# A change to a kernel

A Trainium2 kernel in raw Bass. Each change is traced through the code before it is run; then its result is given, and at the end why.

## The inputs

From the reference program:

~~~python
kernel_name = 'mk_macaron_d2_jaxref_r4_e5dcd2'
~~~

The reference program's inputs, by name, type and shape:

~~~text
L0_attn_x: float32 [4, 1024, 256]
L0_attn_Wq: float32 [256, 256]
L0_attn_Wk: float32 [256, 256]
L0_attn_Wv: float32 [256, 256]
L0_ffn_w_gate: float32 [16, 256]
L0_ffn_w1_e: float32 [16, 128, 256]
L0_ffn_w3_e: float32 [16, 128, 256]
L0_ffn_w2_e: float32 [16, 256, 128]
L0_ffn_w1_s: float32 [256, 256]
L0_ffn_w3_s: float32 [256, 256]
L0_ffn_w2_s: float32 [256, 256]
L1_attn_Wq: float32 [256, 256]
L1_attn_Wk: float32 [256, 256]
L1_attn_Wv: float32 [256, 256]
L1_attn_Wo: float32 [256, 256]
L1_attn_rel: float32 [16, 129]
L1_attn_ln_gamma: float32 [256]
L1_attn_ln_beta: float32 [256]
L1_ffn_weight: float32 [256, 256]
L1_ffn_bias: float32 [256]
~~~

## The kernel

This version passes the check below. Parts that the changes do not touch are left out, as marked.

~~~python
import numpy as np
import concourse.bass as bass
from concourse import mybir
from contextlib import ExitStack
F32 = mybir.dt.float32
F32R = mybir.dt.float32r
BF16 = mybir.dt.bfloat16
U32 = mybir.dt.uint32
ALU = mybir.AluOpType
ACT = mybir.ActivationFunctionType
AXIS = mybir.AxisListType
P = 128
BATCH, SEQ, D = 4, 1024, 256
KD = D // P
BT = SEQ // P
NT = BATCH * BT
CT = 4
CH = CT * P
NCH = NT // CT
CB = SEQ // CH
E, F = 16, 128
# ... lines 22 to 24 left out
HEADS, DH, REL = 16, 16, 128
HG = 4
NHG = HEADS // HG
HP = HG - 1
MQ = 32
BLK, FP6_MAX = 32, 7.5
LN_EPS = 1e-5
BANK = 512
MASKED = -1e30
LOWEST = -3e38
SLOTS = [(0, 0), (0, 1), (0, 2), (1, 0), (1, 1), (2, 0)]
RUNS = [(0, 3), (3, 2), (5, 1)]
KS_ROWS = DH * len(SLOTS)
MROWS = 3
# ... lines 39 to 43 left out
        self.handle, self.step, self.base, self.total = handle, step, 0, 0
# ... lines 45 to 47 left out
    def up(self):
        self.total += self.step
        return self.handle, self.step
# ... lines 51 to 55 left out
    def __call__(self, name, step=1):
# ... lines 57 to 59 left out
    def dma(self, name):
        return self(name, 16)
# ... lines 62 to 68 left out
    def bank(self, use):
        return self.banks[self.place[use] % len(self.banks)]
# ... lines 71 to 77 left out
def macaron(nc, x_d, wg_d, w13_d, w2_d, aq_d, ak_d, av_d, fw_d, fb_d, lq_d, lk_d, lv_d, lo_d,
            rel_d, gamma_d, beta_d, out_d):
    ctx = ExitStack()
    pe, act, dve, pool, sp = nc.tensor, nc.scalar, nc.vector, nc.gpsimd, nc.sync
    uid = [0]
    def sb(stack, name, shape, dt=F32):
        uid[0] += 1
        return stack.enter_context(nc.sbuf_tensor(f"{name}_{uid[0]}", shape, dt))
# ... lines 86 to 92 left out
    with ctx:
        S = Signals(nc, ctx)
        psum = ctx.enter_context(nc.psum_tensor("psum", [P, 8, BANK], F32))
        X = sb(ctx, "x", [P, NT, D])
        ident = sb(ctx, "ident", [P, P])
        identb = sb(ctx, "identb", [P, P], BF16)
# ... lines 99 to 103 left out
        def then(ins):
            ins.then_inc(*chain.up())
            dve.wait_ge(*chain.now())
# ... lines 107 to 163 left out
                self.before = sb(stack, "before", [P, P], BF16)
                self.ones = sb(stack, "ones", [P, P], BF16)
# ... lines 166 to 168 left out
                self.one = sb(stack, "one", [P, NC])
# ... lines 170 to 313 left out
                slot = sb(st, "slot", [P, NT], U32)
# ... lines 315 to 803 left out
            def project(b):
                for c in range(CB):
                    bc = b * CB + c
                    yield [("norm", bc)]
                    for k in range(KD):
                        yield [("turn", KD * bc + k)]
                    if bc == 0:
                        yield [("weights", 0)]
                    for o in range(2 * KD):
                        yield [("qk", 2 * KD * bc + o)]
                    for t2 in range(CT // 2):
                        yield [("v", 2 * bc + t2)]
# ... lines 816 to 834 left out
        def attention_wide():
# ... lines 836 to 857 left out
            with ExitStack() as st:
# ... lines 859 to 869 left out
                def qk_of(i):
                    bc, o = divmod(i, 2 * KD)
                    b, c = divmod(bc, CB)
                    w, dst, scale = ((wq, qt[b % 2], D ** -0.5), (wk, kt[b % 2], 1.0))[o // KD]
                    return b, slice(c * CH, (c + 1) * CH), w, dst, o % KD, scale
# ... lines 875 to 888 left out
                def on_act():
                    act_root(EVERY, 1)
                    for kind, i in order:
# ... lines 892 to 902 left out
                        elif kind == "qk":
# ... lines 904 to 907 left out
                            act.activation(dst[0][:, o, ch], of((kind, i)).bank((kind, i)), ACT.Copy,
                                           scale=scale).then_inc(*p_hi.up())
                        elif kind == "v":
                            b, t2, dst = v_of(i)
# ... lines 912 to 926 left out
                def on_dve():
                    dve_variance(EVERY)
                    dve_rsqrt(EVERY, 1, rstd)
                    for kind, i in order:
# ... lines 931 to 939 left out
                        elif kind == "qk":
                            b, ch, w, dst, o, scale = qk_of(i)
# ... lines 942 to 946 left out
                        elif kind == "v":
                            b, t2, dst = v_of(i)
# ... lines 949 to 966 left out
                        elif kind == "value" and i[1] == 1:
# ... lines 968 to 971 left out
                            dst = X[:, n, :]
# ... lines 973 to 985 left out
                def on_pe():
                    for kind, i in order:
# ... lines 988 to 997 left out
                        elif kind == "qk":
                            b, ch, w, dst, o, scale = qk_of(i)
# ... lines 1000 to 1005 left out
                        elif kind == "v":
                            b, t2, dst = v_of(i)
# ... lines 1008 to 1014 left out
                        elif kind == "score":
                            n, c = i
                            b, t = divmod(n, BT)
                            pair = sc_pair[n % 2]
# ... lines 1019 to 1037 left out
                        elif kind == "value":
                            n, half = i
# ... lines 1040 to 1055 left out
        TILES, WIDTH = 2, 6
        NPAIR = NT // TILES
        def linear_order(final, beside):
# ... lines 1059 to 1070 left out
            def pair(c):
# ... lines 1072 to 1089 left out
            while waiting or active:
# ... lines 1091 to 1095 left out
                for g in active:
                    step = next(g, None)
# ... lines 1098 to 1103 left out
        def linear(final, tables=None):
# ... lines 1105 to 1109 left out
            turned, xt_hi, xt_lo, lin, lin_x = (S(x) for x in ("turned", "xt_hi", "xt_lo", "lin", "lin_x"))
# ... lines 1111 to 1118 left out
            with ExitStack() as st:
                wraw = sb(st, "wraw", [P, KD, D])
                wt = split(st, "wt", [P, KD, D])
                bias, ones = sb(st, "bias", [1, D]), sb(st, "ones", [1, P])
# ... lines 1123 to 1127 left out
                            sb(st, s, [P, NB, BLK])[:, :, :] for s in ("scaled", "power", "even", "odd", "shift"))
# ... lines 1129 to 1136 left out
                rows = lambda a: a[:, :].rearrange("p (n k) -> p n k", n=TILES)
# ... lines 1138 to 1192 left out
                def on_dve():
                    dve_variance(EVERY)
                    dve_rsqrt(EVERY, 1, rstd)
                    for kind, c in order:
# ... lines 1197 to 1243 left out
                            dve.tensor_tensor(flat(q.xt[1]), ring.bank(("turn", c)), flat(q.xt[0]).bitcast(F32),
                                              ALU.subtract).then_inc(*xt_lo.up())
                        elif kind == "sum":
                            dve.wait_ge(*lin(c + 1))
                            dst = flat(X[:, c * TILES:(c + 1) * TILES, :])
# ... lines 1249 to 1298 left out
        class HeadTables:
# ... lines 1300 to 1303 left out
                self.band = sb(stack, "band", [P, 3, NHG, HP, 2 * P], BF16)
                self.band_dve = sb(stack, "band_dve", [P, NHG, 2 * P])
                self.band_q = sb(stack, "band_q", [P, HEADS, 2 * P], BF16)
# ... lines 1307 to 1313 left out
                self.far = sb(stack, "far", [HEADS, 1])
# ... lines 1315 to 1370 left out
            def on_pool(self, kind, i, ring):
                line, far = self.line, self.far
# ... lines 1373 to 1391 left out
                elif kind == "part" and i[1] < 2:
                    hp, part = i
# ... lines 1394 to 1398 left out
            def on_act(self, kind, i, ring):
                if kind == "w_split":
                    view = self.stage[i % 2][:, :].rearrange("p (k o) -> p k o", k=KD)
                    act.wait_ge(*self.staged(i))
                    act.activation(self.qkv[i][0][:, :, :], view, ACT.Copy).then_inc(*self.t_hi.up())
                elif kind == "flip":
                    act.wait_ge(*self.flipped(i + 1))
                    act.activation(flat(self.full), ring.bank((kind, i)), ACT.Copy).then_inc(*self.fulled.up())
                elif kind == "part":
                    hp, part = i
# ... lines 1409 to 1414 left out
                    else:
                        act.wait_ge(*self.left_ok(2 * hp + part))
                    act.activation(self.band[:, part, g, h0:h0 + n, :], now[:, 0:n, :],
                                   ACT.Copy).then_inc(*self.part_ok.up())
                    if part == 1:
                        act.wait_ge(*self.flip_turned(hp + 1))
                        act.activation(flat(self.band_q[:, 2 * hp:2 * hp + 2, :]),
                                       ring.bank(("flip_turn", hp)), ACT.Copy).then_inc(*self.band_q_ok.up())
            def on_pe(self, kind, i, clear):
# ... lines 1424 to 1430 left out
                elif kind == "flip_turn":
                    bank = clear((kind, i))
                    pe.wait_ge(*self.fulled(i + 1))
                    for h in range(2):
                        for j in range(2):
                            c0 = h * 2 * P + (1 - j) * P
                            ins = pe.transpose(bank[:, c0:c0 + P], self.full[:, h, j * P:(j + 1) * P], ident[:, :])
                    ins.then_inc(*self.flip_turned.up())
        CELLS = [(0, 0), (0, 1), (1, 0), (4, 1), (1, 1), (2, 0), (5, 1), (2, 1), (3, 0), (6, 1), (3, 1), (7, 1)]
# ... lines 1440 to 1446 stand in the diff
        def spans(i):
            w = (i + 1) * P
            bw = min(w, 2 * P)
            far = w - bw
            return w, bw, far, min(far, BANK) if w > BANK else 0
        def heads_order():
            def project(b):
                for c in range(CB):
                    bc = b * CB + c
                    yield [("norm", bc)]
                    yield [("add", bc)]
                    yield [("scale", bc)]
                    for k in range(KD):
                        yield [("turn", KD * bc + k)]
                    for o in range(2 * KD):
                        yield [("qk", 2 * KD * bc + o)]
# ... lines 1463 to 1486 stand in the diff
            def conclude(u, placed):
                b, g = divmod(u, NHG)
                while not all(("value", (u, max(i for i, x in enumerate(CELLS) if x[1] == c))) in placed
                              for c in range(CB)):
                    yield []
                yield []
                for t4 in range(CB):
                    yield [("y_turn", CB * u + t4)]
                if g < NHG - 1:
                    return
                yield []
                for t4 in range(CB):
                    bc = b * CB + t4
                    for k in range(KD):
# ... lines 1501 to 1507 stand in the diff
            def more():
# ... lines 1509 to 1518 stand in the diff
                b, g = divmod(u, NHG)
                if g == 0:
                    proj = project(b + 1) if b + 1 < BATCH else iter(())
                while taken[0] <= ends[u]:
# ... lines 1523 to 1536 stand in the diff
                    order.extend(sum(proj, []))
                if u + NR < NU:
                    order.append(("load", u + NR))
                order.extend(sum(tail, []))
                tail = conclude(u, placed)
            for tokens in due:
# ... lines 1543 to 1545 left out
        def attention_heads(tables):
            order = heads_order()
            nth = {}
            for kind, i in order:
                if kind in ("max_far", "max"):
                    nth[kind, i] = sum(1 for x in nth if x[0] == kind)
            MX = ("turn", "qk", "v", "max_far", "max", "max_turn", "y_turn", "yt_turn", "wo")
# ... lines 1553 to 1562 stand in the diff
            score, biased, exped, value, ys_ok = S("score"), S("biased"), S("exp"), S("value"), S("ys")
            y_turned, rden_ok, y_div, yt_turned, yd_ok, wo_ok, heads_x = (S(x) for x in (
                "y_turned", "rden", "y_div", "yt_turned", "yd", "wo", "heads_x"))
            ones_ok, zeroed = S("mrows_ones"), S("y_zero")
            def emptied(use):
                kind, i = use
                if kind == "v":
                    return v1_ok(i + 1)
                if kind == "max_far":
# ... lines 1572 to 1600 stand in the diff
                yd = sb(st, "yd", [P, KD, CH])
                st_bank = lambda n: psum[:, 2 + n % 3, :]
                def cell_of(i):
                    u, cell, pos = i
                    j, c = CELLS[cell]
                    q0, q1 = max(j * P, c * BANK), (c + 1) * BANK
                    return (u * NCELL + cell) * HG + pos, j, c, HEAD_OF[pos], q0, q1, min(q1, (j + 2) * P)
                def qk_of(i):
                    bc, j = divmod(i, 2 * KD)
# ... lines 1610 to 1616 stand in the diff
                            bc, n, o, _ = qk_of(i)
                            b, c = divmod(bc, CB)
# ... lines 1619 to 1649 stand in the diff
                            xc = X[:, i * CT:(i + 1) * CT, :]
                            pool.wait_ge(*normed(i + 1))
                            pool.tensor_tensor(xc, xc, xn[:, :, :], ALU.add).then_inc(*added.up())
                        elif kind == "turn":
                            bc, k = divmod(i, KD)
# ... lines 1655 to 1674 stand in the diff
                    act.wait_ge(*tables.gb_in)
                    for kind, i in order:
                        if kind == "scale":
                            act.wait_ge(*added(i + 1))
                            for t in range(CT):
                                tt = i * CT + t
                                ins = act.activation(xn[:, t, :], xn[:, t, :], ACT.Copy, scale=rstd2[:, tt:tt + 1])
                            ins.then_inc(*scaled.up())
                        elif kind == "turn":
                            bc, k = divmod(i, KD)
# ... lines 1685 to 1691 stand in the diff
                            act.activation(rests[k][:, :], bank, ACT.Identity, bias=gb[:, 1, k:k + 1],
                                           scale=gb[:, 0, k:k + 1]).then_inc(*xt_full.up())
                        elif kind == "qk":
                            bc, n, o, (w, scale) = qk_of(i)
                            if n == 1:
                                act.wait_ge(*S.dma(f"scr_out0{o}")(bc + 1))
                            elif bc:
# ... lines 1699 to 1707 stand in the diff
                            if b >= 2:
                                act.wait_ge(*value((b - 1) * NHG * NCELL))
                            act.wait_ge(*proj(bc * PROJ + 2 * KD + t2 + 1))
                            t0 = c * CT + 2 * t2
                            act.activation(v1[b % 2][:, t0:t0 + 2, :, 0:DH],
                                           mx_ring.bank((kind, i)).rearrange("p (t h d) -> p t h d", t=2, d=DH),
                                           ACT.Copy).then_inc(*v1_ok.up())
                        elif kind == "score":
                            n, j, c, h, q0, q1, b1 = cell_of(i)
                            u, cell, pos = i
                            if n >= NPT:
                                act.wait_ge(*value(n // HG - 2))
                            if near_of[cell] and h >= HP:
                                act.wait_ge(*biased(u * len(near_cells) + near_cells.index(cell) + 1))
                            else:
                                act.wait_ge(*score(n + 1))
                            act.activation(pt[n % NPT][:, 0:q1 - q0], st_bank(n)[:, 0:q1 - q0],
                                           ACT.Exp).then_inc(*exped.up())
                        elif kind == "value":
                            u, cell = i
                            j, c = CELLS[cell]
                            if j == LAST[c]:
                                if u:
                                    act.wait_ge(*y_turned(CB * (u - 1) + c + 1))
                                act.wait_ge(*value(u * NCELL + cell + 1))
                                act.activation(ys[:, c * BANK:(c + 1) * BANK], y_banks[c],
                                               ACT.Copy).then_inc(*ys_ok.up())
                        elif kind == "yt_turn":
# ... lines 1736 to 1739 left out
                            act.activation(yd[:, k, :], mx_ring.bank((kind, i)), ACT.Copy).then_inc(*yd_ok.up())
                def on_dve():
# ... lines 1742 to 1745 left out
                    dve.tensor_scalar(ve[:, :], ve[:, :], LN_EPS, None, ALU.add).then_inc(*S("variance").up())
# ... lines 1747 to 1749 left out
                    for i in range(2):
                        ins = dve.memset(v1[i][:, :, :, DH:DH + 1], 1.0)
                    ins.then_inc(*zeroed.up())
                    for kind, i in order:
                        if kind == "norm":
                            if i:
                                dve.wait_ge(*turned(KD * i))
# ... lines 1757 to 1770 stand in the diff
                            u, h, t = i
                            w, bw, far, cut = spans(t)
                            dve.wait_ge(*far_ok(nth[kind, i] + 1))
                            dve.tensor_reduce(m3[u % 2][:, h * BT + t, 0:1], mx_ring.bank((kind, i))[:, 0:cut], AXIS.X,
                                              ALU.max).then_inc(*far_max.up())
                        elif kind == "max":
                            u, h, t = i
                            w, bw, far, cut = spans(t)
                            n = nth[kind, i]
                            bank = mx_ring.bank((kind, i))
# ... lines 1781 to 1792 stand in the diff
                                              negate=True).then_inc(*row_max.up())
                        elif kind == "max_turn":
                            dve.wait_ge(*max_turned(i + 1))
                            dve.tensor_copy(mt[:, :], mx_ring.bank((kind, i))[0:HG * BT, 0:P]).then_inc(*max_col.up())
                            dve.wait_ge(*max_col(i + 1))
                            if i:
                                dve.wait_ge(*S.dma("m_out")(i))
# ... lines 1800 to 1809 stand in the diff
                                at = st_bank(n)[:, 0:b1 - q0]
                                dve.wait_ge(*score(n + 1))
                                dve.tensor_tensor(at, at, band_dve[:, i[0] % NHG, q0 - j * P:b1 - j * P],
                                                  ALU.add).then_inc(*biased.up())
                        elif kind == "y_turn":
                            u, t4 = divmod(i, CB)
                            b, g = divmod(u, NHG)
                            view = mx_ring.bank((kind, i)).rearrange("p (t h n) -> p t h n", t=CT, h=HG)
                            if i:
                                dve.wait_ge(*y_div(i))
                            if b and g == 0 and t4 == 0:
                                dve.wait_ge(*yt_turned(KD * CB * b))
                            dve.wait_ge(*y_turned(i + 1))
                            dve.reciprocal(rden[:, :, :], view[:, :, :, DH]).then_inc(*rden_ok.up())
                            dve.wait_ge(*rden_ok(i + 1))
                            dve.tensor_tensor(
# ... lines 1826 to 1828 left out
                                ALU.mult).then_inc(*y_div.up())
                        elif kind == "wo":
                            bc, t2 = divmod(i, 2)
                            t0 = bc * CT + 2 * t2
                            dst = X[:, t0:t0 + 2, :].rearrange("p t d -> p (t d)")
                            dve.wait_ge(*added(bc + 1))
                            dve.wait_ge(*wo_ok(i + 1))
                            dve.tensor_tensor(dst, mx_ring.bank((kind, i)), dst, ALU.add).then_inc(*heads_x.up())
                            dve.wait_ge(*heads_x(i + 1))
                            collect(t0, 2)
                def clear(use):
                    if mx_ring.before(use):
                        pe.wait_ge(*emptied(mx_ring.before(use)))
                    return mx_ring.bank(use)
                def on_pe():
                    pe.wait_ge(*tables.wo_in)
                    for kind, i in order:
                        if kind == "turn":
                            bc, k = divmod(i, KD)
                            bank = clear((kind, i))
                            pe.wait_ge(*scaled(bc + 1))
# ... lines 1850 to 1852 left out
                            ins.then_inc(*turned.up())
                        elif kind == "qk":
                            bc, n, o, (w, scale) = qk_of(i)
                            bank = clear((kind, i))
                            pe.wait_ge(*xt_lo(KD * (bc + 1)))
# ... lines 1858 to 1860 left out
                            ins.then_inc(*proj.up())
                        elif kind == "v":
# ... lines 1863 to 1868 left out
                                                lambda a: a[:, k, tt * P:(tt + 1) * P], lambda a: a[:, k, :])
                            ins.then_inc(*proj.up())
                        elif kind in ("max_far", "max"):
                            u, h, t = i
                            w, bw, far, cut = spans(t)
                            r = u % NR
                            c0, c1 = (0, cut) if kind == "max_far" else (cut, w)
# ... lines 1876 to 1883 stand in the diff
                            pe.wait_ge(*row_max(i + 1))
                            pe.transpose(bank[0:HG * BT, 0:P], mm[i % 2][:, :], ident[:, :]).then_inc(*max_turned.up())
                        elif kind == "score":
                            n, j, c, h, q0, q1, b1 = cell_of(i)
                            u, cell, pos = i
# ... lines 1889 to 1909 stand in the diff
                            j, c = CELLS[cell]
                            q0 = max(j * P, c * BANK)
                            first = (u * NCELL + cell) * HG
                            if g == 0 and cell == 0:
                                pe.wait_ge(*v1_ok(2 * CB * (b + 1)))
                            if u and j == FIRST[c]:
                                pe.wait_ge(*ys_ok(CB * (u - 1) + c + 1))
                            pe.wait_ge(*exped(first + HG))
                            for h in range(HG):
                                slot = pt[(first + HEAD_OF.index(h)) % NPT]
# ... lines 1920 to 1931 left out
                        elif kind == "yt_turn":
# ... lines 1933 to 1935 left out
                            pe.wait_ge(*y_div(CB * NHG * (b + 1)))
# ... lines 1937 to 1940 left out
                        elif kind == "wo":
                            bc, t2 = divmod(i, 2)
                            bank = clear((kind, i))
                            pe.wait_ge(*yd_ok(KD * (bc + 1)))
# ... lines 1945 to 1965 left out
            attention_heads(tables)
        linear(True)
def kernel(**inputs):
    import concourse.bacc as bacc
    from concourse.bass_utils import run_bass_kernel_spmd
    a = {k: np.asarray(v) for k, v in inputs.items()}
# ... lines 1972 to 1978 stand in the diff
    w13 = np.stack([up(a["L0_ffn_w1_e"], a["L0_ffn_w1_s"]), up(a["L0_ffn_w3_e"], a["L0_ffn_w3_s"])], 3)
    w2s = a["L0_ffn_w2_s"].reshape(D, NX - E, F).transpose(2, 1, 0)
    w2 = np.concatenate([a["L0_ffn_w2_e"].transpose(2, 0, 1), w2s], 1)
    arrays = {
        "x": a["L0_attn_x"],
        "wg": np.ascontiguousarray(a["L0_ffn_w_gate"].T.reshape(KD, P, E).transpose(1, 0, 2)),
        "w13": np.ascontiguousarray(w13.reshape(P, KD, NX * 2 * F)),
# ... lines 1986 to 1993 left out
    ins = [nc.dram_tensor(n + "_dram", v.shape, mybir.dt.from_np(v.dtype), kind="ExternalInput").ap()
           for n, v in arrays.items()]
# ... lines 1996 to 1999 left out
~~~

## The check

Each version is built for the chip and then run in the instruction-level simulator with its race detector on. The run must end, and the outputs must be finite and agree with the reference within bounds. A version can fail by a data race, a semaphore race, a deadlock, NaN or inf, wrong values, a read of memory that it has not written, or a refusal by the build. The simulator fills memory that was never written with NaN and refuses most reads of bytes that still belong to an earlier tile.

## Change 1, to the kernel above

~~~diff
--- before.py
+++ after.py
@@ -1440,7 +1440,12 @@
         NCELL = len(CELLS)
         HALF = BANK // P
         FIRST, LAST = [{c: next(j for j, h in cells if h == c) for c in range(CB)} for cells in (CELLS, CELLS[::-1])]
-        HEAD_OF = (HG - 1, *range(HG - 1))
+        HALF_ROWS = P // 2
+        PAIR = HG // 2
+        HEAD_OF = (HG - 1, 1, 2, 0)
+        QK_PARTS = [(0, 0), (0, 1), (1, 0)]
+        ROWS = DH * len(QK_PARTS)
+        NPART = 2
         NU = BATCH * NHG
         NR = 3
         QORDER = [x for pair in zip(range(BT - 1, -1, -1), range(BT // 2)) for x in pair]
@@ -1463,24 +1468,22 @@
                     for t2 in range(CT // 2):
                         yield [("v", 2 * bc + t2)]
             def maxima(u):
-                first = [("max_zero", u)]
-                for h in range(HG):
+                yield [("max_zero", u)]
+                for hh in range(PAIR):
                     for i in QORDER:
-                        step = [("max_far", (u, h, i))] if spans(i)[3] else []
-                        yield first + step + [("max", (u, h, i))]
-                        first = []
+                        if spans(i)[3]:
+                            yield [("max_far", (u, half * PAIR + hh, i)) for half in range(2)]
+                        yield [("max", (u, half * PAIR + hh, i)) for half in range(2)]
                 yield [("max_row", u)]
                 yield [("max_turn", u), ("max_part", (u, 0))]
                 yield [("max_rest", (u, 0))]
                 yield [("max_part", (u, 1))]
-                yield [("max_rest", (u, 1))]
-                yield [("max_part", (u, 2))]
                 yield [("max_out", u)]
             due = []
             def attend(u):
                 for cell in range(NCELL):
-                    for pos in range(HG):
-                        yield [("score", (u, cell, pos))]
+                    for pos in range(0, HG, 2):
+                        yield [("score", (u, cell, pos)), ("score", (u, cell, pos + 1)), ("band", (u, cell, pos))]
                     due.append([("value", (u, cell))])
                     if len(due) > 2:
                         yield due.pop(0)
@@ -1501,7 +1504,9 @@
                         yield [("yt_turn", KD * bc + k)]
                     for t2 in range(CT // 2):
                         yield [("wo", 2 * bc + t2)]
-            order = sum(project(0), []) + [("load", u) for u in range(min(NR, NHG))]
+            order = [("ones", 0)] + sum(project(0), []) + [("load", 0)]
+            for u in range(1, NR):
+                order += [("ones", u), ("load", u)]
             stream = [x for u in range(NU) for x in maxima(u)]
             ends = [i for i, x in enumerate(stream) if x[0][0] == "max_out"]
             taken = [0]
@@ -1509,10 +1514,8 @@
                 if taken[0] < len(stream):
                     order.extend(stream[taken[0]])
                 taken[0] += 1
-            more()
-            order.append(("ones", 0))
-            steps, lead = HG * NCELL, 1.5
-            per_u = HG * BT + 7
+            steps, lead = PAIR * NCELL, 1.4
+            per_u = ends[0] + 1
             proj, tail = iter(()), iter(())
             placed = set()
             for u in range(NU):
@@ -1523,14 +1526,15 @@
                     more()
                 step = 0
                 for tokens in attend(u):
-                    order.extend(tokens)
                     if tokens[0][0] == "value":
+                        order.extend(tokens)
                         placed.add(tokens[0])
                         continue
-                    if taken[0] < (u + lead + step / steps) * per_u:
+                    while taken[0] < min((u + lead + step / steps) * per_u, len(stream)):
                         more()
+                    order.extend(tokens)
                     order.extend(next(tail, []))
-                    if step % 3 == 0:
+                    if step % 2 == 0:
                         order.extend(next(proj, []))
                     step += 1
                 if g == 1:
@@ -1553,10 +1557,9 @@
             mx_ring = Ring([u for u in order if u[0] in MX], [psum[:, 5 + i, :] for i in range(3)])
             y_banks = [psum[:, c, :] for c in range(CB)]
             PROJ, NPT = 3 * KD, 3 * HG
-            normed, added, scaled, turned, xt_hi, xt_full, xt_lo, proj = (S(x) for x in (
-                "normed", "x_added", "xn_scaled", "turned", "xt_hi", "xt_full", "xt_lo", "proj"))
-            part0, rest_ok, part1, part2, v1_ok = (S(x) for x in ("part0", "rest", "part1", "part2", "v1"))
-            rest_used = S("rest_used")
+            normed, added, scaled, turned, xt_full, xt_lo, proj = (S(x) for x in (
+                "normed", "x_added", "xn_scaled", "turned", "xt_full", "xt_lo", "proj"))
+            qk_hi, qk_lo, v1_ok = (S(x) for x in ("qk_hi", "qk_lo", "v1"))
             max_zero, far_ok, far_max, near_ok, near_max, row_max = (S(x) for x in (
                 "max_zero", "far_score", "far_max", "near_score", "near_max", "row_max"))
             max_turned, max_col, max_part = S("max_turned"), S("max_col"), S("max_part")
@@ -1572,29 +1575,29 @@
                     return far_max(nth[use] + 1)
                 if kind == "max":
                     return near_max(nth[use] + 1)
-                s = {"turn": xt_full, "qk": rest_ok, "max_turn": max_col, "y_turn": y_div, "yt_turn": yd_ok,
+                s = {"turn": xt_full, "qk": qk_lo, "max_turn": max_col, "y_turn": y_div, "yt_turn": yd_ok,
                      "wo": heads_x}[kind]
                 return s(i + 1)
             near_of = [min((c + 1) * BANK, (j + 2) * P) > max(j * P, c * BANK) for j, c in CELLS]
             near_cells = [i for i in range(NCELL) if near_of[i]]
             with ExitStack() as st:
-                qk_scr = nc.dram_tensor("qk_scr", (2, 2, 3, D, SEQ), BF16, kind="Internal").ap()
-                m_scr = nc.dram_tensor("m_scr", (2, 3, HG * BT, P), BF16, kind="Internal").ap()
+                qk_scr = nc.dram_tensor("qk_scr", (2, 2, NPART, D, SEQ), F32R, kind="Internal").ap()
+                m_scr = nc.dram_tensor("m_scr", (2, NPART, HG * BT, P), F32R, kind="Internal").ap()
                 wo, (wq, wk, wv), gb = tables.wo, tables.qkv, tables.gb
                 band, band_dve, band_q = tables.band, tables.band_dve, tables.band_q
-                qs = [sb(st, f"qs{i}", [KS_ROWS + MROWS, HG, SEQ], BF16) for i in range(NR)]
-                ks = [sb(st, f"ks{i}", [KS_ROWS + MROWS, HG, SEQ], BF16) for i in range(NR)]
+                qs, ks = ([sb(st, f"{n}{i}", [P, PAIR, SEQ], F32R) for i in range(NR)] for n in ("qs", "ks"))
+                unit = sb(st, "unit", [P, 1])
                 v1 = [sb(st, f"v1{i}", [P, BT, HEADS, DH + 1]) for i in range(2)]
-                pt = [sb(st, f"pt{i}", [P, BANK]) for i in range(NPT)]
+                widest = [max(min((c + 1) * BANK, SEQ) - max(j * P, c * BANK) for j, c in CELLS[i::3]) for i in range(3)]
+                pt = [sb(st, f"pt{i}", [P, widest[i // HG]]) for i in range(NPT)]
                 xn = sb(st, "xn", [P, CT, D])
                 xt = split(st, "xt", [P, KD, CH])
-                parts = sb(st, "parts", [P, 3, KD, CH], BF16)
+                parts = sb(st, "parts", [P, NPART, KD, CH], F32R)
                 rests = [sb(st, f"rest{i}", [P, CH]) for i in range(2)]
-                junk = sb(st, "junk", [P, 2 * P], BF16)
                 m3 = [sb(st, f"m3{i}", [P, HG * BT, 3]) for i in range(2)]
                 mm = [sb(st, f"mm{i}", [P, HG * BT]) for i in range(2)]
                 mt = sb(st, "mt", [HG * BT, P])
-                mparts = sb(st, "mparts", [HG * BT, 3, P], BF16)
+                mparts = sb(st, "mparts", [HG * BT, NPART, P], F32R)
                 ys = sb(st, "ys", [P, SEQ])
                 rden = sb(st, "rden", [P, CT, HG])
                 yt = sb(st, "yt", [P, BT, D])
@@ -1610,7 +1613,9 @@
                     n, o = divmod(j, KD)
                     return bc, n, o, ((wq, DH ** -0.5), (wk, 1.0))[n]
                 def stacks_of(r, u):
-                    return S.dma(f"stack_in{r}")(2 * len(SLOTS) * (u // NR + 1))
+                    return S.dma(f"stack_in{r}")(4 * len(QK_PARTS) * (u // NR + 1))
+                def half_of(h):
+                    return h // PAIR * HALF_ROWS, h % PAIR
                 def on_sp():
                     for kind, i in order:
                         if kind == "qk":
@@ -1619,31 +1624,13 @@
                             if b >= 2 and c == 0 and n == 0:
                                 for u in range((b - 1) * NHG - NR, (b - 1) * NHG):
                                     sp.wait_ge(*stacks_of(u % NR, u))
-                            sp.wait_ge(*part2(i + 1))
+                            sp.wait_ge(*qk_lo(i + 1))
                             sp.dma_start(qk_scr[b % 2, n, :, o * P:(o + 1) * P, c * CH:(c + 1) * CH].rearrange(
-                                "i p s -> p i s"), parts[:, :, o, :]).then_inc(*S.dma(f"scr_out{n}{o}").up())
-                        elif kind == "load":
-                            b, g = divmod(i, NHG)
-                            par, slot = b % 2, i % NR
-                            for n in range(2):
-                                for o in range(KD):
-                                    sp.wait_ge(*S.dma(f"scr_out{n}{o}")(CB * (b + 1)))
-                            if i >= NR:
-                                sp.wait_ge(*score((i - NR + 1) * NCELL * HG))
-                            for s0, pair in enumerate(SLOTS):
-                                for n, dst in enumerate((qs[slot], ks[slot])):
-                                    src = qk_scr[par, n, pair[n], g * HG * DH:(g + 1) * HG * DH, :]
-                                    sp.dma_start(dst[s0 * DH:(s0 + 1) * DH, :, :].rearrange("p h s -> p (h s)"),
-                                                 src.rearrange("(d h) s -> d (h s)", h=HG)
-                                                 ).then_inc(*S.dma(f"stack_in{slot}").up())
+                                "i p s -> p i s").bitcast(F32), parts[:, :, o, :].bitcast(F32)).then_inc(*S.dma(f"scr_out{n}{o}").up())
                         elif kind == "max_out":
-                            sp.wait_ge(*max_part(3 * i + 3))
-                            sp.dma_start(m_scr[i % 2].rearrange("i c p -> c i p"),
-                                         mparts[:, :, :]).then_inc(*S.dma("m_out").up())
-                            sp.wait_ge(*S.dma("m_out")(i + 1))
-                            sp.dma_start(qs[i % NR][KS_ROWS:KS_ROWS + MROWS, :, :].rearrange("i h s -> i (h s)"),
-                                         m_scr[i % 2].rearrange("i c p -> i (c p)")
-                                         ).then_inc(*S.dma(f"m_in{i % 2}").up())
+                            sp.wait_ge(*max_part(NPART * (i + 1)))
+                            sp.dma_start(m_scr[i % 2].rearrange("i c p -> c i p").bitcast(F32),
+                                         mparts[:, :, :].bitcast(F32)).then_inc(*S.dma("m_out").up())
                 def on_pool():
                     for kind, i in order:
                         if kind == "add":
@@ -1655,20 +1642,47 @@
                             pool.wait_ge(*xt_full(i + 1))
                             pool.tensor_tensor(xt[1][:, k, :], rests[k % 2][:, :], xt[0][:, k, :].bitcast(F32),
                                                ALU.subtract).then_inc(*xt_lo.up())
-                        elif kind == "qk":
-                            bc, n, o, _ = qk_of(i)
-                            pool.wait_ge(*part1(i + 1))
-                            pool.tensor_tensor(parts[:, 2, o, :], rests[o][:, :], parts[:, 1, o, :],
-                                               ALU.subtract).then_inc(*part2.up())
+                        elif kind == "load":
+                            b, g = divmod(i, NHG)
+                            slot = i % NR
+                            pool.wait_ge(*ones_ok(2 * slot + 2))
+                            for n in range(2):
+                                for o in range(KD):
+                                    pool.wait_ge(*S.dma(f"scr_out{n}{o}")(CB * (b + 1)))
+                            if i >= NR:
+                                pool.wait_ge(*score((i - NR + 1) * NCELL * HG))
+                            for s0, pair in enumerate(QK_PARTS):
+                                for n, dst in enumerate((qs[slot], ks[slot])):
+                                    for half in range(2):
+                                        r0 = half * HALF_ROWS + s0 * DH
+                                        src = qk_scr[b % 2, n, pair[n], (2 * g + half) * PAIR * DH:
+                                                     (2 * g + half + 1) * PAIR * DH, :]
+                                        pool.dma_start(dst[r0:r0 + DH, :, :].rearrange("p h s -> p (h s)"),
+                                                       src.rearrange("(d h) s -> d (h s)", h=PAIR)
+                                                       ).then_inc(*S.dma(f"stack_in{slot}").up())
+                        elif kind == "max_out":
+                            pool.wait_ge(*S.dma("m_out")(i + 1))
+                            for half in range(2):
+                                r0 = half * HALF_ROWS + ROWS
+                                src = m_scr[i % 2][:, half * PAIR * BT:(half + 1) * PAIR * BT, :]
+                                pool.dma_start(qs[i % NR][r0:r0 + NPART, :, :].rearrange("i h s -> i (h s)"),
+                                               src.rearrange("i c p -> i (c p)")
+                                               ).then_inc(*S.dma(f"m_in{i % 2}").up())
                         elif kind == "max_zero":
                             if i >= 2:
                                 pool.wait_ge(*row_max(i - 1))
                             pool.memset(m3[i % 2][:, :, :], LOWEST).then_inc(*max_zero.up())
                         elif kind == "ones":
-                            pool.wait_ge(*max_zero(1))
-                            for r, k in enumerate(ks):
-                                pool.memset(k[KS_ROWS:KS_ROWS + MROWS, :, :], 1.0).then_inc(*ones_ok.up())
-                                pool.wait_ge(*ones_ok(r + 1))
+                            if i == 0:
+                                pool.memset(unit[:, :], 1.0).then_inc(*S("unit").up())
+                                pool.wait_ge(*S("unit")(1))
+                            else:
+                                pool.wait_ge(*xt_lo(KD * CB))
+                            for half in range(2):
+                                rows = slice(half * HALF_ROWS + MQ, half * HALF_ROWS + 2 * MQ)
+                                pool.tensor_copy(ks[i][rows, :, :], unit[rows, :].unsqueeze(2).to_broadcast(
+                                    [MQ, PAIR, SEQ])).then_inc(*ones_ok.up())
+                                pool.wait_ge(*ones_ok(2 * i + half + 1))
                 def on_act():
                     act_root(EVERY, 1)
                     act_root(EVERY, 2)
@@ -1685,7 +1699,6 @@
                             bank = mx_ring.bank((kind, i))
                             if bc:
                                 act.wait_ge(*proj(PROJ * bc))
-                                act.wait_ge(*part2(2 * KD * bc - KD + k + 1))
                             act.wait_ge(*turned(i + 1))
                             act.activation(xt[0][:, k, :], bank, ACT.Identity, bias=gb[:, 1, k:k + 1],
                                            scale=gb[:, 0, k:k + 1])
@@ -1699,9 +1712,7 @@
                                 act.wait_ge(*S.dma(f"scr_out1{o}")(bc))
                             act.wait_ge(*proj(bc * PROJ + i % (2 * KD) + 1))
                             act.activation(parts[:, 0, o, :], mx_ring.bank((kind, i)), ACT.Copy,
-                                           scale=scale).then_inc(*part0.up())
-                            act.wait_ge(*rest_ok(i + 1))
-                            act.activation(parts[:, 1, o, :], rests[o][:, :], ACT.Copy).then_inc(*part1.up())
+                                           scale=scale).then_inc(*qk_hi.up())
                         elif kind == "v":
                             bc, t2 = divmod(i, 2)
                             b, c = divmod(bc, CB)
@@ -1757,14 +1768,10 @@
                             norm(i, xn)
                         elif kind == "qk":
                             bc, n, o, (w, scale) = qk_of(i)
-                            if n == 0:
-                                dve.wait_ge(*xt_lo(KD * bc + o + 1))
-                            else:
-                                dve.wait_ge(*part2(i - KD + 1))
-                            dve.wait_ge(*part0(i + 1))
-                            dve.scalar_tensor_tensor(out=rests[o][:, :], in0=mx_ring.bank((kind, i)), scalar=scale,
-                                                     in1=parts[:, 0, o, :], op0=ALU.mult,
-                                                     op1=ALU.subtract).then_inc(*rest_ok.up())
+                            dve.wait_ge(*qk_hi(i + 1))
+                            dve.scalar_tensor_tensor(out=parts[:, 1, o, :], in0=mx_ring.bank((kind, i)), scalar=scale,
+                                                     in1=parts[:, 0, o, :].bitcast(F32), op0=ALU.mult,
+                                                     op1=ALU.subtract).then_inc(*qk_lo.up())
                         elif kind == "max_zero":
                             dve.wait_ge(*max_zero(i + 1))
                         elif kind == "max_far":
@@ -1781,12 +1788,10 @@
                             dve.wait_ge(*near_ok(n + 1))
                             if far > cut:
                                 dve.tensor_reduce(m3[u % 2][:, h * BT + t, 1:2], bank[:, 0:far - cut], AXIS.X, ALU.max)
-                            if n:
-                                dve.wait_ge(*near_max(n))
+                            banded = bank[:, far - cut:w - cut]
                             dve.tensor_tensor_reduce(
-                                junk[:, 0:bw], bank[:, far - cut:w - cut],
-                                band_q[:, u % NHG * HG + h, 2 * P - bw:2 * P], 1.0, LOWEST, ALU.add, ALU.max,
-                                m3[u % 2][:, h * BT + t, 2:3]).then_inc(*near_max.up())
+                                banded, banded, band_q[:, u % NHG * HG + h, 2 * P - bw:2 * P], 1.0, LOWEST, ALU.add,
+                                ALU.max, m3[u % 2][:, h * BT + t, 2:3]).then_inc(*near_max.up())
                         elif kind == "max_row":
                             dve.wait_ge(*near_max((i + 1) * HG * BT))
                             dve.tensor_reduce(mm[i % 2][:, :], m3[i % 2][:, :, :], AXIS.X, ALU.max,
@@ -1800,10 +1805,10 @@
                         elif kind == "max_part":
                             u, part = i
                             dve.tensor_copy(mparts[:, part, :], mt[:, :]).then_inc(*max_part.up())
-                            dve.wait_ge(*max_part(3 * u + part + 1))
+                            dve.wait_ge(*max_part(NPART * u + part + 1))
                         elif kind == "max_rest":
                             u, part = i
-                            then(dve.tensor_tensor(mt[:, :], mt[:, :], mparts[:, part, :], ALU.subtract))
+                            then(dve.tensor_tensor(mt[:, :], mt[:, :], mparts[:, part, :].bitcast(F32), ALU.subtract))
                         elif kind == "score":
                             n, j, c, h, q0, q1, b1 = cell_of(i)
                             if near_of[i[1]] and h >= HP:
@@ -1876,8 +1881,9 @@
                             bank = clear((kind, i))
                             if h == 0 and t == QORDER[0]:
                                 pe.wait_ge(*stacks_of(r, u))
-                            pe.matmul(bank[:, 0:c1 - c0], qs[r][0:KS_ROWS, h, t * P:(t + 1) * P],
-                                      ks[r][0:KS_ROWS, h, c0:c1], start=True,
+                            r0, hh = half_of(h)
+                            pe.matmul(bank[:, 0:c1 - c0], qs[r][r0:r0 + ROWS, hh, t * P:(t + 1) * P],
+                                      ks[r][r0:r0 + ROWS, hh, c0:c1], start=True,
                                       stop=True).then_inc(*(far_ok if kind == "max_far" else near_ok).up())
                         elif kind == "max_turn":
                             bank = clear((kind, i))
@@ -1889,21 +1895,27 @@
                             r = u % NR
                             if cell == 0 and pos == 0:
                                 if u == 0:
-                                    pe.wait_ge(*ones_ok(NR))
+                                    pe.wait_ge(*ones_ok(2 * NR))
                                     pe.wait_ge(*zeroed(1))
-                                pe.wait_ge(*S.dma(f"m_in{u % 2}")(u // 2 + 1))
+                                pe.wait_ge(*S.dma(f"m_in{u % 2}")(2 * (u // 2 + 1)))
                             if n >= 3:
                                 pe.wait_ge(*exped(n - 2))
-                            bank = st_bank(n)
-                            by_pe = near_of[cell] and h < HP
-                            ins = pe.matmul(bank[:, 0:q1 - q0], ks[r][:, h, j * P:(j + 1) * P], qs[r][:, h, q0:q1],
-                                            start=True, stop=not by_pe)
-                            if by_pe:
-                                for part in range(3):
-                                    ins = pe.matmul(bank[:, 0:b1 - q0], identb[:, :],
-                                                    band[:, part, u % NHG, h, q0 - j * P:b1 - j * P],
-                                                    start=False, stop=(part == 2))
-                            ins.then_inc(*score.up())
+                            r0, hh = half_of(h)
+                            ins = pe.matmul(st_bank(n)[:, 0:q1 - q0], ks[r][r0:r0 + ROWS + NPART, hh, j * P:(j + 1) * P],
+                                            qs[r][r0:r0 + ROWS + NPART, hh, q0:q1], start=True,
+                                            stop=not (near_of[cell] and h < HP))
+                            if not (near_of[cell] and h < HP):
+                                ins.then_inc(*score.up())
+                        elif kind == "band" and near_of[i[1]]:
+                            u, cell, pos = i
+                            for m in range(pos, pos + 2):
+                                n, j, c, h, q0, q1, b1 = cell_of((u, cell, m))
+                                if h < HP:
+                                    for part in range(3):
+                                        ins = pe.matmul(st_bank(n)[:, 0:b1 - q0], identb[:, :],
+                                                        band[:, part, u % NHG, h, q0 - j * P:b1 - j * P],
+                                                        start=False, stop=(part == 2))
+                                    ins.then_inc(*score.up())
                         elif kind == "value":
                             u, cell = i
                             b, g = divmod(u, NHG)
@@ -1972,7 +1984,7 @@
     def turned(w):
         return np.ascontiguousarray(w.T)
     def by_group(w):
-        return np.ascontiguousarray(w.reshape(D, NHG, HG, DH).transpose(0, 1, 3, 2).reshape(D, D))
+        return np.ascontiguousarray(w.reshape(D, 2 * NHG, HG // 2, DH).transpose(0, 1, 3, 2).reshape(D, D))
     def up(we, ws):
         w = np.concatenate([we, ws.reshape(NX - E, F, D)], 0)
         return w.transpose(2, 0, 1).reshape(KD, P, NX, F).transpose(1, 0, 2, 3)
~~~

### Trace

1. The hunks, in order.
- Constants: `HEAD_OF = (3, 1, 2, 0)`, `PAIR = 2`, `HALF_ROWS = 64`, three `QK_PARTS`, `ROWS = 48`, `NPART = 2`.
- Order: maxima pair the two halves, scores come in pairs followed by a `band` token, `ones` moves ahead of each load, and the pacing changes.
- Semaphores: `part0`, `rest`, `part1`, `part2` and `rest_used` go; `qk_hi`, `qk_lo` and `unit` come.
- Buffers: `qs`, `ks`, `parts`, `mparts` and both scratches become F32R; `unit` is new, `pt` narrows, `junk` goes.
- SP loses the loads and the read of `m_scr`; Pool takes them, with a new ones fill.
- ACT and DVE: the qk split has two parts, `near_max` loses a wait, and `banded` is written in place.
- PE: 48- or 50-row operands at partition 0 or 64, with band matmuls split off.
- Host: `by_group` groups by two heads.

2. Space per partition. `qs` and `ks` were 4·1024·2 = 8192 bytes each and are now 2·1024·4 = 8192. `parts` goes from 6144 to 8192, `mparts` from 768 to 1024, `junk` frees 512, and `unit` is tiny. For `pt`, cells 0, 3, 6, 9 have widths 512, 512, 384, 256. Cells 1, 4, 7, 10 peak at 512. Cells 2, 5, 8, 11 are 384, 256, 128, 128. Four tiles shrink by 512 bytes, so the total does not grow materially. Slot `n % 12` gives `i//4 = cell % 3`, since twelve cells divide by three; every exp fits its tile.

3. Are the ones rows written and kept? Pool copies into rows 32..63 and 96..127 of `ks[i]`. Loads then cover rows 0..47 and 64..111, leaving 48, 49, 112 and 113 at 1.0. The load waits `ones_ok(2 * slot + 2)`: 2, 4, 6 for the slots, matching two increments per fill. PE waits 6. `unit` is written and waited on first. Fills 1 and 2 wait `xt_lo(4)`, which Pool itself has reached after two chunks of two turns. No overwrite or unwritten row remains.

4. Load counts and layout. Three parts, two tensors and two halves make 12 DMAs; `stacks_of` expects `4*3*(u//3+1)`, so u=0 gives 12, u=4 gives 24, and the last, u=15, gives 72. Source rows start at `(2*g+half)*32`, laid out `(d h)` with h=2. The host's `reshape(D, 8, 2, 16).transpose(0, 1, 3, 2)` makes exactly that, so head 4g+2·half+hh reaches `qs[r0:.., hh]`. The layouts agree.

5. Can Pool use these DMAs? Source and destination are float32r. The Trainium skill's DMA page says a float32r destination always casts and a cast needs the GpSimd queue. That is where the loads and the row-maximum reads now stand, while SP's DMAs bitcast both sides to F32. Each transfer is legal for its issuer.

6. Does a load overwrite operands in use? Load i waits `score((i-2)*48)`, all scores of unit i-3. The last one, cell 11 head 0, increments after its band matmul, and the skill's PSUM page says matmuls complete in program order. The maxima of that unit are earlier. Scratch reuse at b=2 waits `stacks_of` for units 1, 2 and 3; unit 3's count on slot 0 includes unit 0. Closed.

7. Row maxima through DRAM. SP writes `m_scr`, Pool waits `m_out(i+1)`, then issues two DMAs to rows 48..49 and 112..113. PE waits `2*(u//2+1)`: u=0 wants 2, u=2 wants 4, u=15 wants 16. Source columns `half*16` onward are h*8+t for that half's two heads. Could unit 2's write to `m_scr` overwrite unit 0's unread scratch? The stream is 30 groups per unit: 1 + 2·(8+4) + 5. At the end of unit 0, less than 72 is required, while `max_turn` of unit 2 is entry 86; it falls in unit 1's attention. PE has waited for `m_in0` before that, and `max_turned` leads through DVE to `max_part`. The write is ordered after the reads.

8. The qk split. ACT writes part 0 after its `scr_out` wait and increments `qk_hi`; DVE waits it, writes part 1 and increments `qk_lo`. SP waits `qk_lo`, and the ring frees the bank on it, so neither reader is overtaken. What did the removed `part2` wait protect? The sharing of `rests`. Now only turn uses them: ACT waits `proj(PROJ * bc)` before rewriting, and PE's projections waited `xt_lo(KD*(bc+1))`, Pool's last read. Safe.

9. Maxima. `banded` is fp32 PSUM in place, with one PSUM tensor and `band_q` from SBUF: legal for VectorE. The preceding reduce reads columns below it. The dropped `near_max(n)` wait guarded `junk`; each result now has its own bank and its own m3 column. PE reuses a bank only on `near_max` or `far_max`, and `nth` follows the same new order on both engines. This closes.

10. Score order. For near cell 0, pos 0 is head 3, which increments at once; pos 1, head 1, increments in `band`. Positions 2 and 3 (heads 2, 0) increment in `band` in order. So value n+1 still means score n. Score n+1 waits `exped(n-1)`, needing exp n-2, whose band stood in the previous pair: no cycle. The three banks differ inside a pair. For n=2 the band in `st_bank(2)` accumulates after score 3 starts `st_bank(3)`, so the start clears another bank's bits. Are the 64-row score and the later full-row band a collision of row tiles? The band takes all 128 rows, including those of the score, and matmuls finish in program order. The skill's danger case is two row tiles of one tiling mode, which this is not. Operands at 0 and 64 are legal starts, and inside a pair the opposite halves use separate banks.

11. Can the new pacing deadlock? Unit u+2's maxima begin at 0.6 of attention u, while load u+2 was placed after u-1. Load 4 follows `g == 1`, which flushes project(1). Project(2)'s first v lands near step 18 of unit 4, after value(3, 11) at about step 4. `y_turn` of u-1 is placed near steps 5 to 7, before value(u, 8). Value k-3 is placed before cell k reuses its `pt` slot. Every wait points backward in the order, except ACT's `score` waits for heads 0 to 2 in near cells, which the `band` token of the same pair meets.

12. Accuracy: hi·hi + hi·lo + lo·hi in float32r replaces six bf16 products, and the maximum keeps two parts that cancel in the softmax. No sizeable loss appears. The body of `Signals` and the tail of the value branch are left out. The riskiest new access is Pool's rewrite of `qs` and `ks`, closed by `score((i - NR + 1) * NCELL * HG)`. No fault was found; the forecast is a pass, with leftover risk in builder rules for mixed float32r and bf16 accumulation.

Verdict before the run: it passes the check (chance of passing: 79 in 100).

### Result

The version passed the check. It also gave the right result on a Trainium2 chip.

## Why change 1 passed

A near version failed with a data race:

~~~text
RaceCondition: Serialization hazard (Pool instruction with Q7 core 0 reading SBUF partitions 32-47 then Pool instruction with Q7 core 2 reading SBUF partitions 32-47): the earlier instruction is Pool instruction #278 and engine Pool is only synchronized with Pool instructions through #277 when the current instruction issues; two Q7 cores both reading, or both writing, the same 16 SBUF partitions at the same time can corrupt data and hang the Pool engine (seen on trn2 hardware). Make the Pool engine wait for the earlier instruction's completion before it issues the current one.
Earlier instruction:
[cut]
~~~

From that version to this one:

~~~diff
--- before.py
+++ after.py
@@ -1505,8 +1505,7 @@
                     for t2 in range(CT // 2):
                         yield [("wo", 2 * bc + t2)]
-            order = []
-            for n, tokens in enumerate(project(0)):
-                order += ([("ones", n // 3)] if n % 3 == 0 and n // 3 < NR else []) + tokens
-            order += [("load", u) for u in range(min(NR, NHG))]
+            order = [("ones", 0)] + sum(project(0), []) + [("load", 0)]
+            for u in range(1, NR):
+                order += [("ones", u), ("load", u)]
             stream = [x for u in range(NU) for x in maxima(u)]
             ends = [i for i, x in enumerate(stream) if x[0][0] == "max_out"]
@@ -1647,5 +1646,5 @@
                             b, g = divmod(i, NHG)
                             slot = i % NR
-                            pool.wait_ge(*ones_ok(slot + 1))
+                            pool.wait_ge(*ones_ok(2 * slot + 2))
                             for n in range(2):
                                 for o in range(KD):
@@ -1678,9 +1677,11 @@
                                 pool.memset(unit[:, :], 1.0).then_inc(*S("unit").up())
                                 pool.wait_ge(*S("unit")(1))
+                            else:
+                                pool.wait_ge(*xt_lo(KD * CB))
                             for half in range(2):
                                 rows = slice(half * HALF_ROWS + MQ, half * HALF_ROWS + 2 * MQ)
-                                ins = pool.tensor_copy(ks[i][rows, :, :], unit[rows, :].unsqueeze(2).to_broadcast(
-                                    [MQ, PAIR, SEQ]))
-                            ins.then_inc(*ones_ok.up())
+                                pool.tensor_copy(ks[i][rows, :, :], unit[rows, :].unsqueeze(2).to_broadcast(
+                                    [MQ, PAIR, SEQ])).then_inc(*ones_ok.up())
+                                pool.wait_ge(*ones_ok(2 * i + half + 1))
                 def on_act():
                     act_root(EVERY, 1)
@@ -1895,5 +1896,5 @@
                             if cell == 0 and pos == 0:
                                 if u == 0:
-                                    pe.wait_ge(*ones_ok(NR))
+                                    pe.wait_ge(*ones_ok(2 * NR))
                                     pe.wait_ge(*zeroed(1))
                                 pe.wait_ge(*S.dma(f"m_in{u % 2}")(2 * (u // 2 + 1)))
~~~

The easiest place to break was the new ones fill. `pool.tensor_copy(ks[i][rows, :, :], ...)` reads `unit` from start partition 32 or 96, while other Pool instructions start at 0. Cores are counted from the operand's start. Partitions 32-47 therefore belong to core 0 in the first copy and to core 2 in a start-0 instruction. The message states the rule: two Q7 cores both reading, or both writing, the same 16 partitions can corrupt data and hang Pool, unless Pool waits for the earlier completion.

The near version placed the fills among the tokens of `project(0)` and counted only the second copy of each fill, with no Pool wait on `ones_ok` until the load's `pool.wait_ge(*ones_ok(slot + 1))`, which stood after all of `project(0)`. "Only synchronized through #277" fits the `unit` memset, whose wait is printed. #278 is then likely the first copy of fill 0, and the later instruction likely the start-0 `pool.tensor_tensor` on `xc` and `xn`.

Here `pool.wait_ge(*ones_ok(2 * i + half + 1))` follows each copy, so nothing on Pool issues over it. In the other direction, `pool.wait_ge(*xt_lo(KD * CB))`, value 4, finishes the start-0 subtractions of `project(0)` before fills 1 and 2. The adds come before them through `added`, `scaled`, `turned` and `xt_full`. Within this `on_pool`, fill 0 follows only the waited memset. The load wait (2, 4, 6) and PE's wait of 6 match two increments per fill.

The trace in hindsight. Step 3 came nearest the deciding place: it counted `ones_ok` and quoted "xt_lo(4)". It used them only for written and kept rows, and never asked which Q7 core serves partitions 32-47 in a copy that starts at 32 and in an operation that starts at 0. So the wait after each copy, the line that matters, was not credited with its work. Steps 4 to 8 close load layout, load counts and buffer reuse with correct numbers. The pass settles, for these inputs, the doubt left in step 12 about float32r scores followed by bf16 band matmuls in one accumulation. The chip's right result is reported separately.

To carry over. When a change adds Pool compute instructions that start at a partition other than 0, count the Q7 cores from each operand's start and check for a Pool completion wait both before and after them against neighbours with another start.
